# A change to a kernel

A Trainium2 kernel in raw Bass. Each change is traced through the code before it is run; then its result is given, and at the end why.

## The inputs

The reference program's inputs, by name, type and shape:

~~~text
L0_attn_hidden_states: float32 [16, 256, 128]
L0_attn_Wq: float32 [128, 128]
L0_attn_Wk: float32 [128, 128]
L0_attn_Wv: float32 [128, 128]
L0_attn_Wg: float32 [128, 128]
L0_attn_Wo: float32 [128, 128]
L0_attn_sk_w1: float32 [128, 16]
L0_attn_sk_w2: float32 [16, 256]
L0_attn_sk_b2: float32 [256]
L0_attn_sv_w1: float32 [128, 16]
L0_attn_sv_w2: float32 [16, 256]
L0_attn_sv_b2: float32 [256]
L0_attn_gnorm_w: float32 [32]
L0_ffn_router_ln_w: float32 [128]
L0_ffn_router_ln_b: float32 [128]
L0_ffn_router_w: float32 [128, 8]
L0_ffn_router_b: float32 [8]
L0_ffn_exp_ln_w: float32 [8, 128]
L0_ffn_exp_ln_b: float32 [8, 128]
L0_ffn_w1: float32 [8, 128, 512]
L0_ffn_b1: float32 [8, 512]
L0_ffn_w2: float32 [8, 512, 128]
L0_ffn_b2: float32 [8, 128]
L0_ffn_out_ln_w: float32 [128]
L0_ffn_out_ln_b: float32 [128]
L0_c: float32 [16, 128]
L0_wmod: float32 [128, 768]
~~~

## The kernel

This version passes the check below. Parts that the changes do not touch are left out, as marked.

~~~python
import numpy as np
from contextlib import ExitStack
import concourse.bass as bass
from concourse import mybir
F32 = mybir.dt.float32
BF16 = mybir.dt.bfloat16
U32 = mybir.dt.uint32
ACT = mybir.ActivationFunctionType
ALU = mybir.AluOpType
AX = mybir.AxisListType
P = 128
NB = 16
T = 256
D = 128
H = 4
HD = D // H
M = 64
LOW = 16
NE = 8
FF = 512
NC = FF // P
NT = NB * T // P
EPS = 1e-5
CLAMP = 32.0
UNROLL = 4
PEEL = 4
LAST_LAG = 4
def build(nc, inp, out, debug=None):
    with ExitStack() as ctx:
        def sb(name, shape, dt=F32):
            return ctx.enter_context(nc.sbuf_tensor(name, shape, dt))
        def sem(name):
            return ctx.enter_context(nc.semaphore(name))
        banks = [ctx.enter_context(nc.psum_tensor(f"bank{i}", [P, 512], F32)) for i in range(8)]
        b3, b4, b5, b6, b7 = banks[3:]
# ... lines 36 to 45 left out
        vecT = sb("vecT", [P, 96])
# ... lines 47 to 52 left out
        routw = sb("routw", [P, NE])
        routwg = sb("routwg", [P, NE])
        mod_dram = nc.dram_tensor("mod_dram", [NB, 4 * D], F32, kind="Internal").ap()
        R_LNW, R_LNB, R_RW, R_RB, R_GN, R_C, R_B1 = 0, 8, 16, 17, 18, 32, 48
        NROW = R_B1 + NE * NC
        GA, SB_, CB, GB = 0, 1, 2, 3
        w1s = sb("w1s", [P, NE, FF])
        w2s = sb("w2s", [P, NE, NC, D])
        rbias = sb("rbias", [P, NE])
        b1T = sb("b1T", [P, NE * NC])
        rlog = sb("rlog", [P, NT, NE])
        xhat_dram = nc.dram_tensor("xhat_dram", [P * NT, D], F32, kind="Internal").ap()
        outer, ctx = ctx, ExitStack()
        mv1 = sb("mv1", [P, 2, 2]); st1 = sb("st1", [P, 2, 6]); ve1 = sb("ve1", [P, 2]); rs1 = sb("rs1", [P, 2])
        mv2 = sb("mv2", [P, 2, 2]); st2 = sb("st2", [P, 2, 6]); ve2 = sb("ve2", [P, 2]); rs2 = sb("rs2", [P, 2])
        mv3 = sb("mv3", [P, 2, 2]); st3 = sb("st3", [P, 2, 6]); ve3 = sb("ve3", [P, 2]); rs3 = sb("rs3", [P, 2])
        xn = sb("xn", [P, 2, 2, D])
        hT = sb("hT", [P, 2, T])
        rot = sb("rot", [P, 2, 4, T])
# ... lines 72 to 94 left out
        xn2 = sb("xn2", [P, 2, D]); h2 = sb("h2", [P, 2, D]); h2a = sb("h2a", [P, 2, D])
        xhat = sb("xhat", [P, 2, 2, D])
        xhatT = sb("xhatT", [P, 2, T])
        names = """ld_x ld_w ld_rows ld_ffn set_pool set_dve set_zero low2_ld vec_tp vec_rdy silu_e silu_rdy mod_mm mod_rdy mod_st q_rdy modb_ld0 modb_ld1 modb_ld2 modb_ld3
            wkT_tp out_mm pT_tp s_mm xT_tp xhatT_tp qk_mm v_mm rlog_mm lg_mm a_mm glt_mm lgtok_tp oT_mm skv_mm ms_mm
            lnz_rdy r0_rdy wk_tok_rdy s_copied hT_rdy xhatT_rdy v_rdy rlog_rdy a_copied lT_rdy eg_rdy sq_rdy wexp_rdy pexp_rdy
            ffn_mm ffn_bias ffn_rdy rsln_rdy rs_rdy sigln_rdy sig_rdy
            st1_rdy mv1_rdy ve1_rdy xn_rdy px_rdy nu_rdy rz_rdy x1_rdy st2_rdy mv2_rdy ve2_rdy xn2_rdy h2a_rdy h2_rdy st3_rdy mv3_rdy ve3_rdy
            xhat_rdy ropemul_rdy lg2_rdy mx_rdy lgsub_rdy t1_rdy on_rdy sum_rdy rsum_rdy clip_rdy z_rdy
            rstd1_rdy gate_rdy wob_rdy rstd2_rdy s_masked rope_rdy rstd3_rdy a_masked egc_rdy pnorm_rdy xhat_st0 xhat_st1 dve_chain""".split()
        S = {n: sem(n) for n in names}
        def need(eng, name, batch):
            if isinstance(batch, int) and not 0 <= batch < NB:
                return
            eng.wait_ge(S[name], batch + 1)
        def need_apart(eng, name, batch):
            eng.wait_ge(S["vec_tp"], 1)
            need(eng, name, batch)
        def live(batch):
            return not isinstance(batch, int) or 0 <= batch < NB
        def pipeline(eng, iteration):
            for i in range(PEEL):
                iteration(i, i % UNROLL)
            with eng.Fori(PEEL // UNROLL, NB // UNROLL) as n:
                for k in range(UNROLL):
                    iteration(n * UNROLL + k, k)
            for i in range(NB, NB + LAST_LAG + 1):
                iteration(i, i % UNROLL)
        def slot_loads(batch, slot):
            if isinstance(batch, int):
                return 16 * (batch // 4 + 1)
            return (batch - slot + 4) * 4
        block = ctx.enter_context(nc.Block())
        @block.sync
        def _(sp):
            xv = inp["x"].rearrange("b (c p) d -> p (b c) d", p=P)
            for n, sl in ((0, slice(0, 4)), (1, slice(4, NT))):
                sp.dma_start(x_sb[:, sl, :], xv[:, sl, :]).then_inc(S["ld_x"], 16)
            for dst, name in ((Wq, "Wq"), (Wk, "Wk")):
                sp.dma_start(dst[:], inp[name]).then_inc(S["ld_w"], 16)
            for dst, name in ((Wqr, "Wq"), (Wkr, "Wk")):
                dv = dst[:].rearrange("p (h two c) -> p h two c", h=H, two=2)
                sv = inp[name].rearrange("p (h two c) -> p h two c", h=H, two=2)
                for half in range(2):
                    sp.dma_start(dv[:, :, half, :], sv[:, :, 1 - half, :]).then_inc(S["ld_w"], 16)
            for dst, name in ((Wv, "Wv"), (Wg, "Wg"), (Wo, "Wo"), (cosT, "cosT"), (sinT, "sinT"), (routw, "router_w")):
                sp.dma_start(dst[:], inp[name]).then_inc(S["ld_w"], 16)
            sp.dma_start(low1[:, 0:LOW], inp["sk_w1"]).then_inc(S["ld_w"], 16)
            sp.dma_start(low1[:, LOW:2 * LOW], inp["sv_w1"]).then_inc(S["ld_w"], 16)
            sp.dma_start(rbias[:], inp["router_b"].partition_broadcast(P)).then_inc(S["ld_w"], 16)
            sp.dma_start(w1s[:], inp["w1"].rearrange("e d i -> d e i")).then_inc(S["ld_ffn"], 16)
            sp.dma_start(w2s[:], inp["w2"].rearrange("e (c p) d -> p e c d", p=P)).then_inc(S["ld_ffn"], 16)
            sp.wait_ge(S["mod_rdy"], 1)
            sp.dma_start(mod_dram, mod_rows[:]).then_inc(S["mod_st"], 16)
            sp.wait_ge(S["mod_st"], 16)
            xrows = xhat_dram.rearrange("(p b c) d -> p b (c d)", p=P, c=2)
            def iteration(i, k):
                if live(i):
                    need(sp, "h2_rdy", i - 4)
                    if isinstance(i, int):
                        src = mod_dram[i, 0:3 * D]
                    else:
                        src = mod_dram[bass.ds(i, 1), 0:3 * D].squeeze(0)
                    sp.dma_start(modb[:, k, :], src.partition_broadcast(P)).then_inc(S[f"modb_ld{k}"], 16)
                if live(i - 4):
                    need(sp, "xhat_rdy", i - 4)
                    sp.dma_start(xrows[:, bass.ds(i - 4, 1), :].squeeze(1), xhat[:, k % 2, :, :].rearrange("p c d -> p (c d)")).then_inc(S[f"xhat_st{k % 2}"], 16)
            pipeline(sp, iteration)
        N_W = 15
        @block.gpsimd
        def _(pool):
            def gate_step(a, k):
                need(pool, "sig_rdy", a)
                nc.gpsimd.tensor_tensor(gate[:, k, :], g_sb[:, k % 2, :], eg[:, k % 2, :], ALU.mult).then_inc(S["gate_rdy"], 1)
            nc.gpsimd.memset(ident[:], 1.0).then_inc(S["set_pool"], 1)
# ... lines 170 to 182 left out
            def iteration(i, k):
                a, b, c, e, d = i, i - 1, i - 2, i - 3, i - 4
                kb, kc, ke, kd = (k - 1) % 4, (k - 2) % 4, (k - 3) % 4, (k - 4) % 4
                if live(a):
                    need(pool, "ve1_rdy", a)
                    nc.gpsimd.tensor_tensor(rs1[:], ve1[:], halves[:], ALU.pow).then_inc(S["rstd1_rdy"], 1)
                if live(b):
                    gate_step(b, kb)
                if live(c):
                    pool.wait_ge(S[f"modb_ld{kc}"], slot_loads(c, kc))
                    if isinstance(c, int) and c == 0:
                        pool.wait_ge(S["vec_rdy"], 2)
                    need(pool, "out_mm", c - 2)
                    nc.gpsimd.tensor_tensor(Wob[:, kc % 2, :], Wog[:], modb[:, kc, GA * D:(GA + 1) * D],
                                            ALU.mult).then_inc(S["wob_rdy"], 1)
                if live(e):
                    need(pool, "ve2_rdy", e)
                    nc.gpsimd.tensor_tensor(rs2[:], ve2[:], halves[:], ALU.pow).then_inc(S["rstd2_rdy"], 1)
                if live(b):
                    need_apart(pool, "s_copied", b)
                    causal(S_sb, "s_masked")
                if live(a):
                    need(pool, "ropemul_rdy", a)
                    need(pool, "s_mm", a - 2)
                    nc.gpsimd.tensor_tensor(qT[:], rot[:, k % 2, 0, :], rot[:, k % 2, 1, :], ALU.add).then_inc(S["q_rdy"], 1)
                    need_apart(pool, "q_rdy", a)
                    for h in range(H):
                        nc.gpsimd.tensor_scalar(Qx[:, k % 2, h, :], qT[:], headmask[:, h, 0:1], 1.0, ALU.mult, ALU.mult)
                    nc.gpsimd.tensor_tensor(kT[:, k % 2, :], rot[:, k % 2, 2, :], rot[:, k % 2, 3, :],
                                            ALU.add).then_inc(S["rope_rdy"], 1)
                if live(e):
                    need(pool, "ve3_rdy", e)
                    nc.gpsimd.tensor_tensor(rs3[:], ve3[:], halves[:], ALU.pow).then_inc(S["rstd3_rdy"], 1)
                if live(c):
                    need_apart(pool, "a_copied", c)
                    causal(A_sb, "a_masked")
                if live(a):
                    need_apart(pool, "eg_rdy", a)
                    nc.gpsimd.tensor_scalar(eg[:, k % 2, :], eg[:, k % 2, :], 1e18, 0.0, ALU.min, ALU.max).then_inc(S["egc_rdy"], 1)
                if live(b):
                    need(pool, "rsum_rdy", b)
                    for tile in range(2):
                        v = lgs[:, kb % 2, tile, :].rearrange("p (h m) -> p h m", h=H)
                        last = nc.gpsimd.tensor_tensor(v, v, rsum[:, tile, :].unsqueeze(2).broadcast_to([P, H, M]), ALU.mult)
                    last.then_inc(S["pnorm_rdy"], 1)
            def causal(buf, name):
                d0 = buf[:, 0:2, :].rearrange("p two (h t) -> p (two h) t", h=2)[:, :, 0:P]
                d1 = buf[:, 2, :].rearrange("p (h t) -> p h t", h=H)
                for d in (d0, d1):
                    last = nc.gpsimd.affine_select(out=d, in_=d, compare_op=ALU.is_ge, fill=0.0, base=0,
                                                   pattern=[[0, H], [1, P]], channel_multiplier=-1)
                last.then_inc(S[name], 1)
            pipeline(pool, iteration)
        @block.scalar
        def _(act):
# ... lines 238 to 255 left out
            def iteration(i, k):
# ... lines 257 to 319 left out
                if live(a):
                    need(act, "egc_rdy", a)
                    nc.scalar.activation(eg[:, k % 2, :], eg[:, k % 2, :], ACT.Ln, bias=1.0).then_inc(S["sigln_rdy"], 1)
                    need(act, "sigln_rdy", a)
                    nc.scalar.activation(eg[:, k % 2, :], eg[:, k % 2, :], ACT.Exp, scale=-1.0).then_inc(S["sig_rdy"], 1)
            pipeline(act, iteration)
        @block.vector
        def _(dve):
            chain = [0]
            def link(ins):
                chain[0] += 1
                ins.then_inc(S["dve_chain"], 1)
                dve.wait_ge(S["dve_chain"], chain[0])
# ... lines 333 to 341 left out
            link(nc.vector.tensor_copy(vecT[:, 0:NROW], b3[:, 0:NROW]))
            nc.vector.tensor_copy(cT[:, 0, :], vecT[:, R_C:R_C + NB]).then_inc(S["vec_rdy"], 1)
            dve.wait_ge(S["ld_w"], 16 * N_W)
            nc.vector.tensor_scalar(Wog[:], Wo[:], vecT[:, R_GN:R_GN + 1], None, ALU.mult)
            nc.vector.tensor_scalar(routwg[:], routw[:], vecT[:, R_RW:R_RW + 1], None, ALU.mult).then_inc(S["vec_rdy"], 1)
            dve.wait_ge(S["silu_e"], 1)
            link(nc.vector.tensor_scalar(cT[:, 1, :], cT[:, 1, :], 1.0, None, ALU.add))
# ... lines 349 to 365 left out
            def ln_sums(src2, st, n):
                for tile in range(2):
                    last = nc.vector.bn_stats(st[:, tile, :], src2[tile])
                last.then_inc(S[f"st{n}_rdy"], 1)
            def ln_moments(st, mv, ve, b, n):
                for tile in range(2):
                    last = nc.vector.bn_aggr(mv[:, tile, :], st[:, tile, :])
                last.then_inc(S[f"mv{n}_rdy"], 1)
                need(dve, f"mv{n}_rdy", b)
                nc.vector.tensor_scalar(ve[:], mv[:, :, 1], EPS, None, ALU.add).then_inc(S[f"ve{n}_rdy"], 1)
            def ln_stats(src2, st, mv, ve, b, n):
                ln_sums(src2, st, n)
                need_apart(dve, f"st{n}_rdy", b)
                ln_moments(st, mv, ve, b, n)
            def normalize(dst2, src2, mv, r, name):
                for tile in range(2):
                    last = nc.vector.tensor_scalar(dst2[tile], src2[tile], mv[:, tile, 0:1], r[:, tile:tile + 1],
                                                   ALU.subtract, ALU.mult)
                last.then_inc(S[name], 1)
            def x_tile(b, tile):
                return x_sb[:, bass.ds(b * 2 + tile, 1), :].squeeze(1) if not isinstance(b, int) else x_sb[:, b * 2 + tile, :]
            def iteration(i, k):
                a, b, c, e = i, i - 1, i - 2, i - 3
                kb, kc, ke = (k - 1) % 4, (k - 2) % 4, (k - 3) % 4
                if isinstance(i, int) and i == 1:
                    dve.wait_ge(S["ffn_mm"], 1)
                    nc.vector.tensor_tensor(b1T[:], b6[:, 0:NE * NC], vecT[:, R_B1:R_B1 + NE * NC], ALU.add)
                    nc.vector.tensor_tensor(rbias[:], b6[:, NE * NC:NE * NC + NE], rbias[:], ALU.add).then_inc(S["ffn_bias"], 1)
                    for x in range(NE):
                        last = nc.vector.tensor_scalar(w1s[:, x, :], w1s[:, x, :], vecT[:, R_LNW + x:R_LNW + x + 1], None, ALU.mult)
                    last.then_inc(S["ffn_rdy"], 1)
                if live(a):
                    if isinstance(a, int) and a == 0:
                        dve.wait_ge(S["ld_x"], 32)
                    ln_sums([x_tile(a, 0), x_tile(a, 1)], st1, 1)
                    need(dve, "st1_rdy", a)
                if live(c):
                    need(dve, "pT_tp", c)
# ... lines 404 to 422 left out
                if live(e):
                    need(dve, "out_mm", e)
                    xe = x_sb[:, bass.ds(e * 2, 2), :]
                    nc.vector.tensor_tensor(xe, xe, b7[:, 0:T].rearrange("p (c n) -> p c n", c=2), ALU.add).then_inc(S["x1_rdy"], 1)
                    need_apart(dve, "x1_rdy", e)
                    ln_stats([x_tile(e, 0), x_tile(e, 1)], st2, mv2, ve2, e, 2)
# ... lines 429 to 453 left out
                if live(e):
                    need(dve, "rstd3_rdy", e)
                    if not (isinstance(e, int) and e < 2):
                        dve.wait_ge(S[f"xhat_st{ke % 2}"], (e - ke % 2) * 8)
                    normalize([xhat[:, ke % 2, t, :] for t in range(2)], [h2[:, t, :] for t in range(2)], mv3, rs3, "xhat_rdy")
                if live(b):
                    need(dve, "lgtok_tp", b)
                    need(dve, "pT_tp", b - 2)
                    lgv = b6[:].rearrange("p (g m) -> p g m", m=M)
                    nc.vector.tensor_reduce(mx[:].rearrange("p c h -> p (c h)"), lgv, AX.X, ALU.max).then_inc(S["mx_rdy"], 1)
                    need(dve, "mx_rdy", b)
                    nc.vector.tensor_tensor(lgs[:, kb % 2, :, :].rearrange("p c (h m) -> p (c h) m", h=H), lgv,
# ... lines 466 to 480 left out
                if live(c):
                    need(dve, "rs_rdy", c)
                    need(dve, "out_mm", c - 2)
                    nc.vector.tensor_tensor(onT1[:], b7[:, 0:T], rs[:], ALU.mult).then_inc(S["t1_rdy"], 1)
                    need(dve, "t1_rdy", c)
                    need(dve, "gate_rdy", c)
                    nc.vector.tensor_tensor(onT[:, kc % 2, :], onT1[:], gate[:, kc, :], ALU.mult).then_inc(S["on_rdy"], 1)
                if live(a):
                    need(dve, "clip_rdy", a)
                    for j in range(4):
                        w = wkT[:, k % 2, j, :] if j < 2 else wvT[:, k, j - 2, :]
                        last = nc.vector.tensor_tensor_scan(z[:, k % 2, j, :], ones[:], w, 0.0, ALU.mult, ALU.add)
                    last.then_inc(S["z_rdy"], 1)
            pipeline(dve, iteration)
        @block.tensor
        def _(pe):
            mm, tp = nc.tensor.matmul, nc.tensor.transpose
            pe.wait_ge(S["set_pool"], 9)
            pe.wait_ge(S["ld_rows"], 16 * 11)
            tp(b3[:, 0:P], vec_rows[:], ident[:]).then_inc(S["vec_tp"], 1)
            pe.wait_ge(S["silu_rdy"], 1)
            mm(b3[:, 0:NB], wmod[:, 0:D], cT[:, 3, :], start=True, stop=True)
            mm(b3[:, NB:2 * NB], wmod[:, D:2 * D], cT[:, 3, :], start=True, stop=True)
            mm(b4[0:NB, :], cT[:, 3, :], wmod[:, 2 * D:6 * D], start=True, stop=True).then_inc(S["mod_mm"], 1)
            pe.wait_ge(S["ld_w"], 16 * N_W)
            pe.wait_ge(S["low2_ld"], 64)
            pe.wait_ge(S["set_dve"], 1)
            pe.wait_ge(S["mod_rdy"], 1)
            def iteration(i, k):
                a, b, c, e, d = i, i - 1, i - 2, i - 3, i - 4
                kb, kc, ke, kd = (k - 1) % 4, (k - 2) % 4, (k - 3) % 4, (k - 4) % 4
                if isinstance(i, int) and i == 1:
                    pe.wait_ge(S["ld_ffn"], 32)
                    mm(b6[:, NE * NC:NE * NC + NE], vecT[:, R_RB:R_RB + 1].broadcast_to([P, P]), routw[:], start=True, stop=True)
                    for x in range(NE):
                        for j in range(NC):
                            last = mm(b6[:, x * NC + j:x * NC + j + 1], w1s[:, x, j * P:(j + 1) * P], vecT[:, R_LNB + x:R_LNB + x + 1],
                                      start=True, stop=True)
                    last.then_inc(S["ffn_mm"], 1)
                if live(b):
                    need(pe, "clip_rdy", b)
                    need(pe, "eg_rdy", b)
                    for ch in range(2):
                        for pair in range(2):
                            last = tp(b3[:, ch * T + pair * P:ch * T + (pair + 1) * P],
# ... lines 526 to 542 left out
                if live(b):
# ... lines 544 to 546 left out
                    for n in range(2):
                        mm(banks[n][:], kk[:, 0:P], Qx[:, kb % 2, 2 * n:2 * n + 2, :], start=True, stop=True)
                    mm(banks[2][:], kk[:, P:T], Qx[:, kb % 2, :, P:T], start=True, stop=True).then_inc(S["s_mm"], 1)
                if live(d):
                    need(pe, "xhat_rdy", d)
# ... lines 552 to 603 left out
                if live(a):
                    need(pe, "v_rdy", a)
                    need(pe, "rlog_rdy", d)
                    mm(b3[0:2 * LOW, T:2 * T], low1[:], hT[:, k % 2, :], start=True, stop=True)
                    mm(b3[:, 0:T], Wg[:], hT[:, k % 2, :], start=True, stop=True).then_inc(S["glt_mm"], 1)
                if live(b):
                    need(pe, "lg2_rdy", b)
# ... lines 611 to 631 left out
                    last.then_inc(S["skv_mm"], 1)
                if live(c):
                    need(pe, "sq_rdy", c)
                    need(pe, "lgsub_rdy", b)
                    need(pe, "px_rdy", c)
                    mm(b6[:, 0:T], headmean[:], sq[:], start=True, stop=True).then_inc(S["ms_mm"], 1)
            pipeline(pe, iteration)
        ctx.close()
        ctx = outer
        NC2 = 2 * NT
        STEPS = 8
        NS = -(-(NC2 + NE - 1) // STEPS) * STEPS
        NROUND = NS // STEPS
        LAG_T, LAG_U, LAG_D = 3, 4, 5
        RING = 4
        PAIR = NB // (NROUND - 1)
        GROUP = 4
        NG = NT // GROUP
        I32 = mybir.dt.int32
        b2b = sb("b2b", [P, NE, D])
        olw, olb = sb("olw", [P, D]), sb("olb", [P, D])
        gbb = sb("gbb", [P, NB, D])
        outw = sb("outw", [P, NB, D])
        iota_e = sb("iota_e", [P, NE])
        iota_lo = sb("iota_lo", [P, P])
        iota_hi = sb("iota_hi", [P, NS])
        token = sb("token", [P, 1]); column = sb("column", [P, NC2])
        spare = sb("spare", [P, NS])
        upper = sb("upper", [P, P])
        top, topi = sb("top", [P, NT, 8]), sb("topi", [P, NT, 8], U32)
        topf = sb("topf", [P, NT, 2])
        pw = sb("pw", [P, NT, 4])
        onehot = sb("onehot", [P, NE, NC2])
        tot = sb("tot", [P, NE, NC2])
        cum = sb("cum", [P, NE, NC2])
        ones_c = sb("ones_c", [P, NE * NC2])
        cnt = sb("cnt", [P, NE]); cnt_i = sb("cnt_i", [P, NE], I32); ntile = sb("ntile", [P, NE]); tend = sb("tend", [P, NE])
        shift = sb("shift", [P, NE])
        slot_f = sb("slot_f", [P, NC2]); slot_i = sb("slot_i", [P, NC2], I32)
        hi_i = sb("hi_i", [P, NC2], I32); lo_i = sb("lo_i", [P, NC2], I32)
        hi_f = sb("hi_f", [P, NC2]); lo_f = sb("lo_f", [P, NC2])
        ohlo = sb("ohlo", [P, NC2, P], BF16)
        ohhi = sb("ohhi", [P, NC2, NS], BF16)
        ohcode = sb("ohcode", [P, NC2, 2, NS], BF16)
        CH = 8
        past = sb("past", [P, NE - 1, NS])
        exp_f = sb("exp_f", [P, NS]); exp_i = sb("exp_i", [P, NS], I32)
# ... lines 679 to 682 left out
        waited = sb("waited", [1, 1])
# ... lines 684 to 687 left out
        ROWS = P * NC2 + P * NS
        y_dram = nc.dram_tensor("y_dram", [ROWS, D], F32, kind="Internal").ap()
# ... lines 690 to 694 left out
        halves4 = sb("halves4", [P, GROUP])
        yn = sb("yn", [P, GROUP, D]); yo = sb("yo", [P, 2, GROUP, D])
        names = """f_ld f_ops f_iota f_s0 f_s f_oh f_count ohlo_rdy ohcol_rdy ohhi_rdy ohtok_rdy gelu_rdy inv_rdy inv_mm idx_set f_fin outb_rdy waits_done
            idxr_rdy gath0 gath1 gath2 gath3 tile_tp xgT_rdy w1c_rdy up_mm hid_rdy down_mm y_rdy scat0 scat1 scat2 scat3
            yk_ld0 yk_ld1 yk_ld2 y0_rdy acc_rdy st4_rdy mv4_rdy ve4_rdy rs4_rdy nmr_rdy yn_rdy yo_rdy out_rdy out_st""".split()
# ... lines 700 to 702 left out
        NF_OPS = 3
        def need_tile(eng, name, n, k):
            if isinstance(n, int) and not 0 <= n * STEPS + k < NS:
                return
            eng.wait_ge(S[name], n * STEPS + k + 1)
        def need_ring(eng, name, n, k):
            if isinstance(n, int) and not 0 <= n * STEPS + k < NS:
                return
            eng.wait_ge(S[f"{name}{k % RING}"], (n * (STEPS // RING) + k // RING + 1) * 16)
        def has_tile(n, k):
            return not isinstance(n, int) or 0 <= n * STEPS + k < NS
        def tiles(eng, step):
            for k in range(STEPS):
                step(0, k)
            with eng.Fori(1, NROUND) as n:
                for k in range(STEPS):
                    step(n, k)
            for k in range(LAG_D + 1):
                step(NROUND, k)
        def groups(eng, step, lag):
            step(0, True)
            with eng.Fori(1, NG) as g:
                step(g, True)
            if lag:
                step(NG, False)
        @block.sync
        def _(sp):
            sp.dma_start(b2b[:], inp["b2"].rearrange("e d -> (e d)").partition_broadcast(P).rearrange("p (e d) -> p e d", e=NE)).then_inc(S["f_ld"], 16)
            sp.dma_start(olw[:], inp["out_ln_w"].partition_broadcast(P)).then_inc(S["f_ld"], 16)
            sp.dma_start(olb[:], inp["out_ln_b"].partition_broadcast(P)).then_inc(S["f_ld"], 16)
            sp.dma_start(gbb[:], mod_dram[:, GB * D:(GB + 1) * D].partition_broadcast(P)).then_inc(S["f_ld"], 16)
            for r in range(RING):
                sp.wait_ge(S[f"scat{r}"], 16 * (NS // RING))
            yv = y_dram[0:P * NC2, :].rearrange("(p g c) d -> p g (c d)", p=P, g=NG)
            ov = out.rearrange("b (c p) d -> p (b c) d", p=P)
            def load(g, r):
                sp.dma_start(yk[:, r, :, :, :].rearrange("p t k d -> p (t k d)"), yv[:, g, :]).then_inc(S[f"yk_ld{r}"], 16)
            for g in range(NG):
                if g >= 3:
                    sp.wait_ge(S["acc_rdy"], g - 2)
                load(g, g % 3)
            for g in range(NG):
                sp.wait_ge(S["out_rdy"], g + 1)
                sp.dma_start(ov[:, g * GROUP:(g + 1) * GROUP, :], x_sb[:, g * GROUP:(g + 1) * GROUP, :]).then_inc(S["out_st"], 16)
            sp.wait_ge(S["out_st"], 16 * NG)
        @block.gpsimd
        def _(pool):
            small = dict(allow_small_or_imprecise_dtypes=True)
            nc.gpsimd.iota(iota_e[:], pattern=[[1, NE]], base=0, channel_multiplier=0, **small)
            nc.gpsimd.iota(iota_lo[:], pattern=[[1, P]], base=0, channel_multiplier=0, **small)
            nc.gpsimd.iota(iota_hi[:], pattern=[[1, NS]], base=0, channel_multiplier=0, **small)
            nc.gpsimd.iota(token[:], pattern=[[0, 1]], base=0, channel_multiplier=1, **small)
            nc.gpsimd.iota(column[:], pattern=[[1, NC2]], base=1, channel_multiplier=0, **small)
            nc.gpsimd.iota(spare[:], pattern=[[P, NS]], base=P * NC2 + 1, channel_multiplier=1, **small)
            nc.gpsimd.memset(ones_c[:], 1.0)
            nc.gpsimd.memset(upper[:], 1.0).then_inc(S["f_iota"], 1)
            pool.wait_ge(S["f_iota"], 1)
            nc.gpsimd.affine_select(out=upper[:], in_=upper[:], compare_op=ALU.is_ge, fill=0.0, base=-1,
                                    pattern=[[1, P]], channel_multiplier=-1)
            nc.gpsimd.memset(halves4[:], -0.5).then_inc(S["f_iota"], 1)
            for c in range(0, NC2, CH):
                pool.wait_ge(S["ohhi_rdy"], c // CH + 1)
                nc.gpsimd.tensor_tensor(ohcode[:, c:c + CH, 1, :], ohhi[:, c:c + CH, :], column[:, c:c + CH].unsqueeze(2).broadcast_to([P, CH, NS]),
                                        ALU.mult).then_inc(S["ohcol_rdy"], 1)
            for r in range(2):
                pool.wait_ge(S[f"xhat_st{r}"], 16 * NB // 2)
            def step(n, k):
                kk = (k - LAG_D) % STEPS
                need_tile(pool, "tile_tp", n, k - RING)
                need_tile(pool, "idxr_rdy", n, k)
                need_tile(pool, "y_rdy", n, k - LAG_D)
                if has_tile(n, k):
                    need_tile(pool, "waits_done", n, k - 1)
                    nc.gpsimd.tensor_tensor(waited[:], halves4[0:1, 0:1], halves4[0:1, 0:1], ALU.mult).then_inc(S["waits_done"], 1)
                if has_tile(n, k):
                    nc.gpsimd.indirect_dma_start(xg[:, k % RING, :], None, xhat_dram,
                                                 bass.IndirectOffsetOnAxis(idxr[:, k, 0:1], 0)).then_inc(S[f"gath{k % RING}"], 16)
                if has_tile(n, k - LAG_D):
                    nc.gpsimd.indirect_dma_start(y_dram, bass.IndirectOffsetOnAxis(idxr[:, kk, 1:2], 0),
                                                 y[:, kk % RING, :], None).then_inc(S[f"scat{kk % RING}"], 16)
            tiles(pool, step)
            for g in range(NG + 2):
                if g < NG:
                    pool.wait_ge(S["ve4_rdy"], g + 1)
                    if g >= 2:
                        pool.wait_ge(S["yn_rdy"], g - 1)
                    nc.gpsimd.tensor_tensor(rs4[:, g % 2, :], ve4[:], halves4[:], ALU.pow).then_inc(S["rs4_rdy"], 1)
                if g >= 2:
                    pool.wait_ge(S["f_fin"], NROUND - 1)
                    pool.wait_ge(S["yo_rdy"], g - 1)
                    xg_ = x_sb[:, (g - 2) * GROUP:(g - 1) * GROUP, :]
                    nc.gpsimd.tensor_tensor(xg_, xg_, yo[:, g % 2], ALU.add).then_inc(S["out_rdy"], 1)
        @block.scalar
        def _(act):
            act.wait_ge(S["f_s0"], 1)
            nc.scalar.activation(pw[:, :, 1], pw[:, :, 0], ACT.Exp).then_inc(S["f_s"], 1)
            act.wait_ge(S["f_s"], 1)
            for c in range(0, NC2, CH):
                act.wait_ge(S["ohhi_rdy"], c // CH + 1)
                nc.scalar.activation(ohcode[:, c:c + CH, 0, :], ohhi[:, c:c + CH, :], ACT.Copy, scale=token[:, 0:1]).then_inc(S["ohtok_rdy"], 1)
            nc.scalar.activation(hid[:, 0, 0, 0:1], pw[:, 0, 1:2], ACT.Gelu).then_inc(S["gelu_rdy"], 1)
            act.wait_ge(S["gelu_rdy"], 1)
            def step(n, k):
                if has_tile(n, k - LAG_U):
                    r = (k - LAG_U) % 2
                    need_tile(act, "w1c_rdy", n, k - LAG_U)
                    need_tile(act, "down_mm", n, k - LAG_U - 2)
                    need_tile(act, "up_mm", n, k - LAG_U)
                    for j in range(NC):
                        last = nc.scalar.activation(hid[:, r, j, :], up_bank[r][:, j * P:(j + 1) * P], ACT.Gelu, bias=b1c[:, r, j:j + 1])
                    last.then_inc(S["hid_rdy"], 1)
            tiles(act, step)
            for g in range(NG + 1):
                if g < NG:
                    act.wait_ge(S[f"yk_ld{g % 3}"], 16 * (g // 3 + 1))
                    if g >= 2:
                        act.wait_ge(S["acc_rdy"], g - 1)
                    for t in range(GROUP):
                        last = nc.scalar.activation(y0[:, g % 2, t, :], yk[:, g % 3, t, 0, :], ACT.Copy, scale=pw[:, g * GROUP + t, 2:3])
                    last.then_inc(S["y0_rdy"], 1)
                if g >= 1:
                    act.wait_ge(S["nmr_rdy"], g)
                    if g >= 2:
                        act.wait_ge(S["yo_rdy"], g - 1)
                    for t in range(GROUP):
                        last = nc.scalar.activation(yn[:, t, :], acc[:, (g - 1) % 2, t, :], ACT.Identity, scale=rs4[:, (g - 1) % 2, t:t + 1], bias=nmr[:, (g - 1) % 2, t:t + 1])
                    last.then_inc(S["yn_rdy"], 1)
        @block.vector
        def _(dve):
            n_ops = [0]
            def link(ins):
                n_ops[0] += 1
                ins.then_inc(S["f_ops"], 1)
                dve.wait_ge(S["f_ops"], n_ops[0])
            tt, ts = nc.vector.tensor_tensor, nc.vector.tensor_scalar
            link(tt(rlog[:], rlog[:], rbias[:].unsqueeze(1).broadcast_to([P, NT, NE]), ALU.add))
            for j in range(NT):
                last = nc.vector.max(top[:, j, :], rlog[:, j, :])
            link(last)
            for j in range(NT):
                last = nc.vector.max_index(topi[:, j, :], top[:, j, :], rlog[:, j, :])
            link(last)
            tt(pw[:, :, 0], top[:, :, 1], top[:, :, 0], ALU.subtract).then_inc(S["f_s0"], 1)
            link(nc.vector.tensor_copy(topf[:], topi[:, :, 0:2]))
            dve.wait_ge(S["f_iota"], 2)
            tt(onehot[:].rearrange("p e (t k) -> p e t k", k=2), iota_e[:].unsqueeze(2).unsqueeze(3).broadcast_to([P, NE, NT, 2]),
               topf[:].unsqueeze(1).broadcast_to([P, NE, NT, 2]), ALU.is_equal).then_inc(S["f_oh"], 1)
            dve.wait_ge(S["f_s"], 1)
            link(ts(pw[:, :, 2], pw[:, :, 1], 1.0, None, ALU.add))
            link(nc.vector.reciprocal(pw[:, :, 2], pw[:, :, 2]))
            link(tt(pw[:, :, 3], pw[:, :, 1], pw[:, :, 2], ALU.mult))
            dve.wait_ge(S["f_count"], 2)
            link(nc.vector.tensor_copy(tot[:], banks[1][:].rearrange("p (e c) -> p e c", e=NE)))
            link(nc.vector.tensor_tensor_scan(cum[:].rearrange("p e c -> p (e c)"), ones_c[:], tot[:].rearrange("p e c -> p (e c)"), 0.0, ALU.mult, ALU.add))
# ... lines 857 to 876 left out
            for c in range(0, NC2, CH):
                tt(ohhi[:, c:c + CH, :], iota_hi[:].unsqueeze(1).broadcast_to([P, CH, NS]),
                   hi_f[:, c:c + CH].unsqueeze(2).broadcast_to([P, CH, NS]), ALU.is_equal).then_inc(S["ohhi_rdy"], 1)
                tt(ohlo[:, c:c + CH, :], iota_lo[:].unsqueeze(1).broadcast_to([P, CH, P]),
                   lo_f[:, c:c + CH].unsqueeze(2).broadcast_to([P, CH, P]), ALU.is_equal).then_inc(S["ohlo_rdy"], 1)
            link(tt(past[:], iota_hi[:].unsqueeze(1).broadcast_to([P, NE - 1, NS]), tend[:, 0:NE - 1].unsqueeze(2).broadcast_to([P, NE - 1, NS]), ALU.is_ge))
            link(nc.vector.tensor_reduce(exp_f[:], past[:].rearrange("p e s -> p s e"), AX.X, ALU.add))
# ... lines 884 to 896 left out
            def expert_of(n, k):
                if isinstance(n, int):
                    j = n * STEPS + k
                    return dve.value_load(exp_i[0:1, j:j + 1], min_val=0, max_val=NE - 1)
                return dve.value_load(exp_i[0:1, bass.ds(n * STEPS + k, 1)], min_val=0, max_val=NE - 1)
            def step(n, k):
                if has_tile(n, k):
                    need_ring(dve, "scat", n, k - STEPS)
                    nc.vector.tensor_copy(idxr[:, k, :], idx[:, bass.ds(n * STEPS + k, 1), :].squeeze(1)).then_inc(S["idxr_rdy"], 1)
                if has_tile(n, k - LAG_T):
                    kk = k - LAG_T
                    e = expert_of(n, kk)
                    need_tile(dve, "hid_rdy", n, kk - 2)
                    nc.vector.tensor_copy(w1c[:, kk % 2, :], w1s[:, bass.ds(e, 1), :].squeeze(1))
                    nc.vector.tensor_copy(b1c[:, kk % 2, :], b1T[:, bass.ds(e * NC, NC)]).then_inc(S["w1c_rdy"], 1)
                    need_tile(dve, "tile_tp", n, kk)
                    nc.vector.tensor_copy(xgT[:, kk % 2, :], tile_bank[kk % 2][:, 0:P]).then_inc(S["xgT_rdy"], 1)
                if has_tile(n, k - LAG_D):
                    kk = k - LAG_D
                    e = expert_of(n, kk)
                    need_ring(dve, "scat", n, kk - RING)
                    need_tile(dve, "down_mm", n, kk)
                    tt(y[:, kk % RING, :], down_bank[kk % 2][:, 0:D], b2b[:, bass.ds(e, 1), :].squeeze(1), ALU.add).then_inc(S["y_rdy"], 1)
            def output_factors(n):
                b0, w = (n - 1) * PAIR, PAIR
                gv = gbb[:, bass.ds(b0, w), :]
                tt(outw[:, bass.ds(b0, w), :], gv, olw[:].unsqueeze(1).broadcast_to([P, w, D]), ALU.mult)
                tt(gv, gv, olb[:].unsqueeze(1).broadcast_to([P, w, D]), ALU.mult).then_inc(S["outb_rdy"], 1)
                dve.wait_ge(S["outb_rdy"], n)
                xv = x_sb[:, bass.ds(b0 * 2, 2 * w), :].rearrange("p (b c) d -> p b c d", c=2)
                tt(xv, xv, gv.unsqueeze(2).broadcast_to([P, w, 2, D]), ALU.add).then_inc(S["f_fin"], 1)
            for k in range(STEPS):
                step(0, k)
# ... lines 930 to 936 left out
            for g in range(NG + 1):
# ... lines 938 to 954 left out
                if g >= 1:
# ... lines 956 to 959 left out
                    v = lambda a: a.rearrange("p (b c) d -> p b c d", c=2)
                    tt(v(yo[:, (g - 1) % 2]), v(yn[:]), outw[:, b0:b0 + GROUP // 2, :].unsqueeze(2).broadcast_to([P, GROUP // 2, 2, D]), ALU.mult).then_inc(S["yo_rdy"], 1)
                if g < NG:
                    dve.wait_ge(S["st4_rdy"], g + 1)
# ... lines 964 to 967 left out
                    ts(ve4[:], mv4[:, g % 2, :, 1], EPS, None, ALU.add).then_inc(S["ve4_rdy"], 1)
        @block.tensor
        def _(pe):
            mm = nc.tensor.matmul
            pe.wait_ge(S["f_oh"], 1)
            oh = onehot[:].rearrange("p e c -> p (e c)")
            mm(banks[1][:], ones_c[:, 0:P], oh, start=True, stop=True).then_inc(S["f_count"], 1)
            mm(banks[0][:], upper[:], oh, start=True, stop=True).then_inc(S["f_count"], 1)
            for c in range(NC2):
                if c % CH == 0:
                    pe.wait_ge(S["ohlo_rdy"], c // CH + 1)
                    pe.wait_ge(S["ohcol_rdy"], c // CH + 1)
                    pe.wait_ge(S["ohtok_rdy"], c // CH + 1)
                last = mm(banks[2][:, 0:2 * NS], ohlo[:, c, :], ohcode[:, c, :, :], start=c == 0, stop=c == NC2 - 1)
            last.then_inc(S["inv_mm"], 1)
            pe.wait_ge(S["idx_set"], 1)
            pe.wait_ge(S["ffn_rdy"], 1)
            def step(n, k):
                if has_tile(n, k - LAG_T):
                    kk = k - LAG_T
                    need_tile(pe, "xgT_rdy", n, kk - 2)
                    need_ring(pe, "gath", n, kk)
                    nc.tensor.transpose(tile_bank[kk % 2][:, 0:P], xg[:, kk % RING, :], ident[:]).then_inc(S["tile_tp"], 1)
                if has_tile(n, k - LAG_U):
                    kk = k - LAG_U
                    need_tile(pe, "hid_rdy", n, kk - 2)
                    need_tile(pe, "xgT_rdy", n, kk)
                    for j in range(NC):
                        last = mm(up_bank[kk % 2][:, j * P:(j + 1) * P], w1c[:, kk % 2, j * P:(j + 1) * P], xgT[:, kk % 2, :], start=True, stop=True)
                    last.then_inc(S["up_mm"], 1)
                if has_tile(n, k - LAG_D):
                    kk = k - LAG_D
                    if isinstance(n, int):
                        e = pe.value_load(exp_i[0:1, n * STEPS + kk:n * STEPS + kk + 1], min_val=0, max_val=NE - 1)
                    else:
                        e = pe.value_load(exp_i[0:1, bass.ds(n * STEPS + kk, 1)], min_val=0, max_val=NE - 1)
                    need_tile(pe, "y_rdy", n, kk - 2)
                    need_tile(pe, "hid_rdy", n, kk)
                    for j in range(NC):
                        last = mm(down_bank[kk % 2][:, 0:D], hid[:, kk % 2, j, :], w2s[:, bass.ds(e, 1), j, :].squeeze(1), start=j == 0, stop=j == NC - 1)
                    last.then_inc(S["down_mm"], 1)
            tiles(pe, step)
_INS = dict(x="L0_attn_hidden_states", Wq="L0_attn_Wq", Wk="L0_attn_Wk", Wv="L0_attn_Wv", Wg="L0_attn_Wg", Wo="L0_attn_Wo",
# ... lines 1011 to 1015 left out
def rope_tables():
    half = HD // 2
    inv_freq = (1.0 / 10000.0 ** (np.arange(half, dtype=np.float32) / half)).astype(np.float32)
    ang = np.arange(T, dtype=np.float32)[None, :] * inv_freq[:, None]
    cos, sin = np.cos(ang), np.sin(ang)
    return (np.ascontiguousarray(np.tile(np.concatenate([cos, cos]), (H, 1))),
            np.ascontiguousarray(np.tile(np.concatenate([-sin, sin]), (H, 1))))
def kernel(**inputs):
    import concourse.bacc as bacc
    from concourse.bass_utils import run_bass_kernel_spmd
    nc = bacc.Bacc("TRN2", target_bir_lowering=False, num_devices=1)
    arrays = {n: np.ascontiguousarray(inputs[full]) for n, full in _INS.items()}
    arrays["cosT"], arrays["sinT"] = rope_tables()
    aps = {n: nc.dram_tensor(f"in_{n}", a.shape, F32, kind="ExternalInput").ap() for n, a in arrays.items()}
    out = nc.dram_tensor("out", [NB, T, D], F32, kind="ExternalOutput").ap()
    build(nc, aps, out)
    r = run_bass_kernel_spmd(nc, [{f"in_{n}": a for n, a in arrays.items()}], core_ids=[0])
    return r.results[0]["out"]
~~~

## The check

Each version is built for the chip and then run in the instruction-level simulator with its race detector on. The run must end, and the outputs must be finite and agree with the reference within bounds. A version can fail by a data race, a semaphore race, a deadlock, NaN or inf, wrong values, a read of memory that it has not written, or a refusal by the build. The simulator fills memory that was never written with NaN and refuses most reads of bytes that still belong to an earlier tile.

## Change 1, to the kernel above

~~~diff
--- before.py
+++ after.py
@@ -62,6 +62,7 @@
         b1T = sb("b1T", [P, NE * NC])
         rlog = sb("rlog", [P, NT, NE])
         xhat_dram = nc.dram_tensor("xhat_dram", [P * NT, D], F32, kind="Internal").ap()
+        top, topi = sb("top", [P, NT, 8]), sb("topi", [P, NT, 8], U32)
         outer, ctx = ctx, ExitStack()
         mv1 = sb("mv1", [P, 2, 2]); st1 = sb("st1", [P, 2, 6]); ve1 = sb("ve1", [P, 2]); rs1 = sb("rs1", [P, 2])
         mv2 = sb("mv2", [P, 2, 2]); st2 = sb("st2", [P, 2, 6]); ve2 = sb("ve2", [P, 2]); rs2 = sb("rs2", [P, 2])
@@ -98,7 +99,7 @@
         names = """ld_x ld_w ld_rows ld_ffn set_pool set_dve set_zero low2_ld vec_tp vec_rdy silu_e silu_rdy mod_mm mod_rdy mod_st q_rdy modb_ld0 modb_ld1 modb_ld2 modb_ld3
             wkT_tp out_mm pT_tp s_mm xT_tp xhatT_tp qk_mm v_mm rlog_mm lg_mm a_mm glt_mm lgtok_tp oT_mm skv_mm ms_mm
             lnz_rdy r0_rdy wk_tok_rdy s_copied hT_rdy xhatT_rdy v_rdy rlog_rdy a_copied lT_rdy eg_rdy sq_rdy wexp_rdy pexp_rdy
-            ffn_mm ffn_bias ffn_rdy rsln_rdy rs_rdy sigln_rdy sig_rdy
+            ffn_mm ffn_bias ffn_rdy top_step top_rdy rsln_rdy rs_rdy sigln_rdy sig_rdy
             st1_rdy mv1_rdy ve1_rdy xn_rdy px_rdy nu_rdy rz_rdy x1_rdy st2_rdy mv2_rdy ve2_rdy xn2_rdy h2a_rdy h2_rdy st3_rdy mv3_rdy ve3_rdy
             xhat_rdy ropemul_rdy lg2_rdy mx_rdy lgsub_rdy t1_rdy on_rdy sum_rdy rsum_rdy clip_rdy z_rdy
             rstd1_rdy gate_rdy wob_rdy rstd2_rdy s_masked rope_rdy rstd3_rdy a_masked egc_rdy pnorm_rdy xhat_st0 xhat_st1 dve_chain""".split()
@@ -160,6 +161,8 @@
                     need(sp, "xhat_rdy", i - 4)
                     sp.dma_start(xrows[:, bass.ds(i - 4, 1), :].squeeze(1), xhat[:, k % 2, :, :].rearrange("p c d -> p (c d)")).then_inc(S[f"xhat_st{k % 2}"], 16)
             pipeline(sp, iteration)
+            for r in range(2):
+                sp.wait_ge(S[f"xhat_st{r}"], 16 * NB // 2)
         N_W = 15
         @block.gpsimd
         def _(pool):
@@ -384,16 +387,36 @@
                 last.then_inc(S[name], 1)
             def x_tile(b, tile):
                 return x_sb[:, bass.ds(b * 2 + tile, 1), :].squeeze(1) if not isinstance(b, int) else x_sb[:, b * 2 + tile, :]
+            def best_two(b0, b1):
+                dve.wait_ge(S["rlog_rdy"], b1)
+                tiles = slice(2 * b0, 2 * b1)
+                nc.vector.tensor_tensor(rlog[:, tiles, :], rlog[:, tiles, :], rbias[:].unsqueeze(1).broadcast_to([P, 2 * (b1 - b0), NE]),
+                                        ALU.add).then_inc(S["top_step"], 1)
+                top_count[0] += 1
+                dve.wait_ge(S["top_step"], top_count[0])
+                for j in range(2 * b0, 2 * b1):
+                    last = nc.vector.max(top[:, j, :], rlog[:, j, :])
+                last.then_inc(S["top_step"], 1)
+                top_count[0] += 1
+                dve.wait_ge(S["top_step"], top_count[0])
+                for j in range(2 * b0, 2 * b1):
+                    last = nc.vector.max_index(topi[:, j, :], top[:, j, :], rlog[:, j, :])
+                last.then_inc(S["top_rdy"], 1)
+            top_count = [0]
             def iteration(i, k):
                 a, b, c, e = i, i - 1, i - 2, i - 3
                 kb, kc, ke = (k - 1) % 4, (k - 2) % 4, (k - 3) % 4
                 if isinstance(i, int) and i == 1:
                     dve.wait_ge(S["ffn_mm"], 1)
-                    nc.vector.tensor_tensor(b1T[:], b6[:, 0:NE * NC], vecT[:, R_B1:R_B1 + NE * NC], ALU.add)
-                    nc.vector.tensor_tensor(rbias[:], b6[:, NE * NC:NE * NC + NE], rbias[:], ALU.add).then_inc(S["ffn_bias"], 1)
+                    nc.vector.tensor_tensor(b1T[:], b7[:, 0:NE * NC], vecT[:, R_B1:R_B1 + NE * NC], ALU.add)
+                    nc.vector.tensor_tensor(rbias[:], b7[:, NE * NC:NE * NC + NE], rbias[:], ALU.add).then_inc(S["ffn_bias"], 1)
+                if isinstance(i, int) and i == NB:
+                    dve.wait_ge(S["ffn_bias"], 1)
                     for x in range(NE):
                         last = nc.vector.tensor_scalar(w1s[:, x, :], w1s[:, x, :], vecT[:, R_LNW + x:R_LNW + x + 1], None, ALU.mult)
                     last.then_inc(S["ffn_rdy"], 1)
+                if isinstance(i, int) and i >= NB:
+                    best_two(0 if i == NB else i - 6, i - 5)
                 if live(a):
                     if isinstance(a, int) and a == 0:
                         dve.wait_ge(S["ld_x"], 32)
@@ -492,6 +515,7 @@
                         last = nc.vector.tensor_tensor_scan(z[:, k % 2, j, :], ones[:], w, 0.0, ALU.mult, ALU.add)
                     last.then_inc(S["z_rdy"], 1)
             pipeline(dve, iteration)
+            best_two(NB - 1, NB)
         @block.tensor
         def _(pe):
             mm, tp = nc.tensor.matmul, nc.tensor.transpose
@@ -509,14 +533,6 @@
             def iteration(i, k):
                 a, b, c, e, d = i, i - 1, i - 2, i - 3, i - 4
                 kb, kc, ke, kd = (k - 1) % 4, (k - 2) % 4, (k - 3) % 4, (k - 4) % 4
-                if isinstance(i, int) and i == 1:
-                    pe.wait_ge(S["ld_ffn"], 32)
-                    mm(b6[:, NE * NC:NE * NC + NE], vecT[:, R_RB:R_RB + 1].broadcast_to([P, P]), routw[:], start=True, stop=True)
-                    for x in range(NE):
-                        for j in range(NC):
-                            last = mm(b6[:, x * NC + j:x * NC + j + 1], w1s[:, x, j * P:(j + 1) * P], vecT[:, R_LNB + x:R_LNB + x + 1],
-                                      start=True, stop=True)
-                    last.then_inc(S["ffn_mm"], 1)
                 if live(b):
                     need(pe, "clip_rdy", b)
                     need(pe, "eg_rdy", b)
@@ -635,6 +651,16 @@
                     need(pe, "lgsub_rdy", b)
                     need(pe, "px_rdy", c)
                     mm(b6[:, 0:T], headmean[:], sq[:], start=True, stop=True).then_inc(S["ms_mm"], 1)
+                if isinstance(i, int) and i == 0:
+                    ffn_biases()
+            def ffn_biases():
+                pe.wait_ge(S["ld_ffn"], 32)
+                mm(b7[:, NE * NC:NE * NC + NE], vecT[:, R_RB:R_RB + 1].broadcast_to([P, P]), routw[:], start=True, stop=True)
+                for x in range(NE):
+                    for j in range(NC):
+                        last = mm(b7[:, x * NC + j:x * NC + j + 1], w1s[:, x, j * P:(j + 1) * P], vecT[:, R_LNB + x:R_LNB + x + 1],
+                                  start=True, stop=True)
+                last.then_inc(S["ffn_mm"], 1)
             pipeline(pe, iteration)
         ctx.close()
         ctx = outer
@@ -653,15 +679,14 @@
         gbb = sb("gbb", [P, NB, D])
         outw = sb("outw", [P, NB, D])
         iota_e = sb("iota_e", [P, NE])
-        iota_lo = sb("iota_lo", [P, P])
-        iota_hi = sb("iota_hi", [P, NS])
+        iota_lo = sb("iota_lo", [P, P], BF16)
+        iota_hi = sb("iota_hi", [P, NS], BF16)
         token = sb("token", [P, 1]); column = sb("column", [P, NC2])
         spare = sb("spare", [P, NS])
-        upper = sb("upper", [P, P])
-        top, topi = sb("top", [P, NT, 8]), sb("topi", [P, NT, 8], U32)
+        upper = sb("upper", [P, P], BF16); ones_b = sb("ones_b", [P, P], BF16)
         topf = sb("topf", [P, NT, 2])
         pw = sb("pw", [P, NT, 4])
-        onehot = sb("onehot", [P, NE, NC2])
+        onehot = sb("onehot", [P, NE, NC2], BF16)
         tot = sb("tot", [P, NE, NC2])
         cum = sb("cum", [P, NE, NC2])
         ones_c = sb("ones_c", [P, NE * NC2])
@@ -669,7 +694,7 @@
         shift = sb("shift", [P, NE])
         slot_f = sb("slot_f", [P, NC2]); slot_i = sb("slot_i", [P, NC2], I32)
         hi_i = sb("hi_i", [P, NC2], I32); lo_i = sb("lo_i", [P, NC2], I32)
-        hi_f = sb("hi_f", [P, NC2]); lo_f = sb("lo_f", [P, NC2])
+        hi_f = sb("hi_f", [P, NC2], BF16); lo_f = sb("lo_f", [P, NC2], BF16)
         ohlo = sb("ohlo", [P, NC2, P], BF16)
         ohhi = sb("ohhi", [P, NC2, NS], BF16)
         ohcode = sb("ohcode", [P, NC2, 2, NS], BF16)
@@ -755,6 +780,7 @@
             nc.gpsimd.iota(column[:], pattern=[[1, NC2]], base=1, channel_multiplier=0, **small)
             nc.gpsimd.iota(spare[:], pattern=[[P, NS]], base=P * NC2 + 1, channel_multiplier=1, **small)
             nc.gpsimd.memset(ones_c[:], 1.0)
+            nc.gpsimd.memset(ones_b[:], 1.0)
             nc.gpsimd.memset(upper[:], 1.0).then_inc(S["f_iota"], 1)
             pool.wait_ge(S["f_iota"], 1)
             nc.gpsimd.affine_select(out=upper[:], in_=upper[:], compare_op=ALU.is_ge, fill=0.0, base=-1,
@@ -764,8 +790,6 @@
                 pool.wait_ge(S["ohhi_rdy"], c // CH + 1)
                 nc.gpsimd.tensor_tensor(ohcode[:, c:c + CH, 1, :], ohhi[:, c:c + CH, :], column[:, c:c + CH].unsqueeze(2).broadcast_to([P, CH, NS]),
                                         ALU.mult).then_inc(S["ohcol_rdy"], 1)
-            for r in range(2):
-                pool.wait_ge(S[f"xhat_st{r}"], 16 * NB // 2)
             def step(n, k):
                 kk = (k - LAG_D) % STEPS
                 need_tile(pool, "tile_tp", n, k - RING)
@@ -835,13 +859,7 @@
                 ins.then_inc(S["f_ops"], 1)
                 dve.wait_ge(S["f_ops"], n_ops[0])
             tt, ts = nc.vector.tensor_tensor, nc.vector.tensor_scalar
-            link(tt(rlog[:], rlog[:], rbias[:].unsqueeze(1).broadcast_to([P, NT, NE]), ALU.add))
-            for j in range(NT):
-                last = nc.vector.max(top[:, j, :], rlog[:, j, :])
-            link(last)
-            for j in range(NT):
-                last = nc.vector.max_index(topi[:, j, :], top[:, j, :], rlog[:, j, :])
-            link(last)
+            dve.wait_ge(S["top_rdy"], NB - (NB - 6))
             tt(pw[:, :, 0], top[:, :, 1], top[:, :, 0], ALU.subtract).then_inc(S["f_s0"], 1)
             link(nc.vector.tensor_copy(topf[:], topi[:, :, 0:2]))
             dve.wait_ge(S["f_iota"], 2)
@@ -971,7 +989,7 @@
             mm = nc.tensor.matmul
             pe.wait_ge(S["f_oh"], 1)
             oh = onehot[:].rearrange("p e c -> p (e c)")
-            mm(banks[1][:], ones_c[:, 0:P], oh, start=True, stop=True).then_inc(S["f_count"], 1)
+            mm(banks[1][:], ones_b[:], oh, start=True, stop=True).then_inc(S["f_count"], 1)
             mm(banks[0][:], upper[:], oh, start=True, stop=True).then_inc(S["f_count"], 1)
             for c in range(NC2):
                 if c % CH == 0:
~~~

### Trace

1. The hunks in order.
- `top`, `topi` move from phase 2 to before `outer, ctx = ctx, ExitStack()`.
- Semaphores `top_step` and `top_rdy` are added.
- `sp` waits for `xhat_st0/1` after its pipeline, and pool's phase 2 waits on them go.
- DVE gains `best_two`. The bias adds read b7 instead of b6, and the `w1s` scaling moves from i == 1 to i == NB. `best_two` runs at i = 16..20 and once after the pipeline.
- PE's bias matmuls move from b6 at the start of iteration 1 to b7 at the end of iteration 0.
- `iota_lo`, `iota_hi`, `upper`, `onehot`, `hi_f` and `lo_f` become BF16, and `ones_b` is new.
- DVE's phase 2 add, max and max_index over `rlog` give way to one wait.
- The count matmul uses `ones_b`.

2. Ranges of `best_two`. NT = 16·256/128 = 32. i = 16 gives (0, 11), tiles 0..21. i = 17 gives (11, 12), tiles 22 and 23. i = 18 gives (12, 13), i = 19 gives (13, 14), i = 20 gives (14, 15), tiles 28 and 29. The final call (15, 16) takes tiles 30 and 31. Each tile is covered once, so the bias is never added twice. The tail is `range(NB, NB + LAST_LAG + 1)` = 16..20, five calls, plus one makes six. The phase 2 wait is `NB - (NB - 6)` = 6, which matches.

3. Is `rlog` written before it is read? The wait is `dve.wait_ge(S["rlog_rdy"], b1)`. PE's `need(pe, "rlog_rdy", d)` shows one increment per batch. For b1 = 11, batches 0..10 are complete. The slice ends at tile 21, while the writer may then be at batch 11 or later, tiles 22 and up. The accesses are disjoint. The writer itself is left out.

4. Can that wait deadlock? PE's rlog work for batch d falls in iteration d + 4. At DVE i = 16, batch 10 is needed (PE iteration 14). At i = 20, batch 14 is needed (PE iteration 18). The last call needs batch 15 (PE iteration 19), after DVE has issued everything through iteration 20. The waits reach two iterations back, and DVE's work for the last batch e = 15 is at i = 18, before any wait for it. The printed PE waits ask nothing of a later DVE iteration.

5. Same-engine dependencies inside `best_two`. A read after write on DVE needs a semaphore by the Trainium skill's Vector engine page. The add increments `top_step` to 1, then DVE waits for 1; the last max increments to 2, then DVE waits for 2. The second call reaches 3 and 4, the sixth 11 and 12. Only the last max signals, and the DVE queue is strict FIFO, so the earlier ones precede it. `top_count` is bound before the pipeline calls the function. `rbias` was written at i = 1, and `dve.wait_ge(S["ffn_bias"], 1)` at i = 16 stands before the first call.

6. `w1s` scaling at i = 16. Its other users are the bias matmuls, which must read unscaled weights. DVE waited for `ffn_mm` at i = 1, so those reads are over. `ffn_rdy` is still incremented once, and phase 2 PE waits for 1. DVE's own phase 2 reads of `w1s` come after several completed waits on later DVE instructions (`top_step`, `f_ops`). The loop iterations 4..15 have a register index and do not trace these branches, while 16 is a Python integer, so each branch is emitted exactly once.

7. PE's move to b7. Operands: `w1s` needs `ld_ffn` 32, which is waited for inside `ffn_biases`; both loads are issued before SP's wait for `mod_rdy`. `vecT` was finished before `vec_rdy`, and `mod_rdy` lies later on that chain. Outputs are columns 0..31 and 32..39, within 512 fp32. Every matmul has start and stop, so clearing the bank's written-bits spoils only a group left open there; none is printed at that point.

8. Is b7 free at the end of iteration 0? The printed users are `b7[:, 0:T]` for c (onT1) and for e (x1), live from iterations 2 and 3. Iteration 0 has only batch a live. PE passed `need(pe, "v_rdy", a)` before the gate matmul, so v's evacuation is over even if it used this bank. Lines 552 to 603 are left out, so a further b7 user cannot be excluded.

9. Next, DVE reads b7 at the head of iteration 1. May PE write that bank meanwhile? The printed early PE writes of iteration 1 go to b3 and to banks 0 to 2. Work on a = 1 needs normalized data that DVE's statistics must precede, and `ln_sums` stands after the bias adds in DVE's queue. Work on c begins at iteration 2, and its `lg2_rdy`, `px_rdy` class signals also come from DVE or depend on it. Since DVE completes in queue order, any such signal implies that the b7 reads ended. Nothing printed writes b7 in between. b6 loses a user, and its remaining printed writers keep their waits.

10. Does DVE's wait for `ffn_mm` at i = 1 form a cycle? PE needs only iteration 0 signals and `ld_ffn`. DVE's last wait in iteration 0 is for `clip_rdy`, which follows the low-rank matmul that PE issues with `glt_mm`, before `ffn_biases`. There is no cycle.

11. The xhat stores. The removed pool waits were for 128 on each semaphore. Even and odd batches give 8 stores each, 8·16 = 128 = `16 * NB // 2`. SP now holds the block open until they land. Does the block's end order pool's first gather? Phase 2 loads `b2b` with no wait into space that phase 1 gave up, so the program relies on the block end for every engine.

12. `top_rdy` is used after `ctx.close()`. `ffn_rdy` is used likewise and was met in phase 2, as were `xhat_st0/1` at 128, so values survive the close. Two more semaphores bring the printed total to about 148.

13. BF16 exactness. NS = 72 and P = 128, so the iotas hold at most 71 and 127, integers that BF16 holds exactly. `hi_f` ≤ 71 and `lo_f` ≤ 127 also fit. `onehot`, `upper` and `ones_b` hold 0 or 1. Both matmul operands are now BF16, accumulating in fp32 up to 128. `past` compares BF16 with fp32 `tend`, and VectorE computes in fp32. The scan over `tot` keeps the fp32 `ones_c`. The left-out lines 857 to 876 use `onehot`; a product stored back in it would be rounded, which no printed line shows.

14. Who writes `ones_b` before PE reads it? Its memset precedes the `upper` memset that signals `f_iota`. DVE waits for 2 before `onehot`, and PE waits for `f_oh`. `affine_select` on `upper` lies between the two increments, each core works its own partitions, and `halves4` increments after it.

15. Space. Phase 1 grows by 2·32·8·4 = 2048 bytes per partition; phase 2 shrinks overall. The phase 1 total cannot be formed from the printed lines.

16. Weighing. No printed line gives a certain fault. The riskiest new access is DVE's read of b7 at iteration 1, closed by `dve.wait_ge(S["ffn_mm"], 1)` on one side and by DVE's queue order before any later b7 writer on the other. The remaining doubts are an unseen b7 user and an unseen store into `onehot`. The forecast is that the version passes.

Verdict before the run: it passes the check (chance of passing: 77 in 100).

### Result

The version passed the check.

## Why change 1 passed

A near version failed with a data race:

~~~text
RaceCondition: Single-core race (core 0)
WRITE(halves4) without proper synchronization with prior op READ(xhat) that updates xhat_st1 to 128, but this WRITE only waited on xhat_st1 >= 112. The prior op is SDMA packets on HWDGE queue of SP (qSPDynamicHW) engines 0,1,2,3,4,5,6,7,8,9,10,11,12,13,14,15 (#50 on engine 0).
Prior Instruction I-156 :  SP DMACopy wait:S[xhat_rdy]>=16 out=[dt.float32@xhat_dram_set+3840:[[4096, 128], [1, 256]]] in=[dt.float32@xhat_set+256:[[512, 128], [1, 256]]] queue=qSPDynamicHW mode=Copy oob_is_err=True cce_op=AluOpType.bypass single_packet=False ant_dge_precooked=True  update:S[xhat_st1]+=16
[cut]
~~~

From that version to this one:

~~~diff
--- before.py
+++ after.py
@@ -162,4 +162,6 @@
                     sp.dma_start(xrows[:, bass.ds(i - 4, 1), :].squeeze(1), xhat[:, k % 2, :, :].rearrange("p c d -> p (c d)")).then_inc(S[f"xhat_st{k % 2}"], 16)
             pipeline(sp, iteration)
+            for r in range(2):
+                sp.wait_ge(S[f"xhat_st{r}"], 16 * NB // 2)
         N_W = 15
         @block.gpsimd
@@ -789,6 +791,4 @@
                 nc.gpsimd.tensor_tensor(ohcode[:, c:c + CH, 1, :], ohhi[:, c:c + CH, :], column[:, c:c + CH].unsqueeze(2).broadcast_to([P, CH, NS]),
                                         ALU.mult).then_inc(S["ohcol_rdy"], 1)
-            for r in range(2):
-                pool.wait_ge(S[f"xhat_st{r}"], 16 * NB // 2)
             def step(n, k):
                 kk = (k - LAG_D) % STEPS
~~~

The riskiest place is SBUF reuse at `ctx.close()`: phase 2 buffers are laid over `xhat` while SP's last stores may still be reading it.

In the near version, SP issued the store of batch 15 (`xhat_dram` offset 3840 = 15·256, `xhat` slot 1) and left the block without waiting. The message names WRITE(`halves4`) against that read: `xhat_st1` would reach 128, but only 112 had been waited for. 112 is DVE's own wait `(e - ke % 2) * 8` at e = 15. Pool's wait for 128 stood after `nc.gpsimd.memset(halves4[:], -0.5)`, so it guarded the gathers and not this write.

The passing version puts `sp.wait_ge(S[f"xhat_st{r}"], 16 * NB // 2)` directly after SP's pipeline. SP ends its phase 1 block only when both semaphores hold 128, so every phase 2 write and gather comes later. The deciding rule is the DMA page's: only the full completion increment shows that a DMA is finished.

The first kernel had the same late pool waits. Likely its layout protected it: by the printed declarations, the change takes 3728 bytes per partition from phase 2 buffers declared before `halves4`, so `halves4` moves down onto `xhat` slot 1. The addresses are not printed.

On a chip. No chip run of this version is shown, and a pass in the simulator leaves that open.

The trace in hindsight. The forecast was right. Step 11 decided it, with "SP now holds the block open until they land" and 8·16 = 128. It asked only about pool's gather and about `b2b`, and never noted that new buffers may overlie `xhat` while a store reads it, or that `halves4` is written before the removed waits. Steps 8 and 9 rest partly on left-out PE lines, step 7 on the unseen writer of `mod_rdy`, and step 10 on the unseen writer of `clip_rdy`. The pass settles, for the simulator, the doubts about another b7 user, the phase 1 space and a rounded store into `onehot`.

To carry over. When a change moves or shrinks buffers in a phase that reuses freed SBUF, check that each DMA still reading the old buffers is waited for to its full count before the phase ends, not merely before the first use of the DMA's destination.
